# Hand-synchronised graph-attention kernel: output-side stages (sum copy, turn back, normalise, h, ELU, x load, store) moved to later points of the software pipeline, with one more peeled round

A Trainium2 kernel in raw Bass, reviewed for correctness before it was run.

## The reference

~~~python
import numpy as np
import jax
import jax.numpy as jnp
def _softmax(x, axis=-1):
    return jax.nn.softmax(x, axis=axis)
def _gelu(x):
    return jax.nn.gelu(x, approximate=True)
def _silu(x):
    return jax.nn.silu(x)
def _sigmoid(x):
    return jax.nn.sigmoid(x)
def _layernorm(x, axis=-1, eps=1e-5):
    m = jnp.mean(x, axis=axis, keepdims=True)
    v = jnp.var(x, axis=axis, keepdims=True)
    return (x - m) / jnp.sqrt(v + eps)
def _scatter_add(tgt, idx, src, axis=0):
    return tgt.at[idx].add(src)
def _segment_sum(src, seg, n):
    return jax.ops.segment_sum(src, seg, n)
kernel_name = 'mk_adj_preln_d1_adj_64_7ad53e'
def setup_inputs(seed: int = 0):
    np.random.seed(seed)
    _w = jnp.asarray
    def _rec_inputs():
        import jax
        import jax.numpy as jnp
        _gk = jax.random.key(seed)
        x = -9.806e-05 + 1 * jax.random.normal(jax.random.fold_in(_gk, 1), (8192, 64), jnp.float32)
        _a = jax.random.bernoulli(jax.random.fold_in(_gk, 2), 0.000488281, (8192, 8192))
        _a = jnp.logical_or(_a, jnp.swapaxes(_a, -1, -2))
        _a = jnp.logical_or(_a, jnp.eye(8192, dtype=bool))
        adj = _a.astype(jnp.int32)
        return x, adj
    x, adj = _rec_inputs()
    def _L0_gnn_setup():
        import jax, jax.numpy as jnp
        import numpy as np
        ALPHA = 0.2
        NEG_BIG = -9000000000000000.0
        key = jax.random.key(seed)
        k1, k2, k3, k4, k5 = jax.random.split(key, 5)
        N, M, F_in, F_out = (8192, 8192, 64, 64)
        item_embs = jax.random.normal(k1, (N, F_in), dtype=jnp.float32)
        entity_embs = jax.random.normal(k2, (M, F_in), dtype=jnp.float32)
        adj = jax.random.randint(k3, (N, M), 0, 2, dtype=jnp.int32)
        W = jax.random.normal(k4, (F_in, F_out), dtype=jnp.float32)
        a = jax.random.normal(k5, (2 * F_out, 1), dtype=jnp.float32)
        return {'item_embs': item_embs, 'entity_embs': entity_embs, 'adj': adj, 'W': W, 'a': a}
    _L0_gnn_all = _L0_gnn_setup()
    _L0_gnn_in = {k: v for k, v in _L0_gnn_all.items() if k in ('entity_embs', 'W', 'a', )}
    del _L0_gnn_all
    return {
        "x": x,
        "adj": adj,
        "L0_gnn_entity_embs": _L0_gnn_in["entity_embs"],
        "L0_gnn_W": _L0_gnn_in["W"],
        "L0_gnn_a": _L0_gnn_in["a"],
    }
def reference(x, adj, L0_gnn_entity_embs, L0_gnn_W, L0_gnn_a):
    import jax
    import jax.numpy as jnp
    def _L0_gnn_ref(item_embs, entity_embs, adj, W, a):
        import jax, jax.numpy as jnp
        import numpy as np
        ALPHA = 0.2
        NEG_BIG = -9000000000000000.0
        F_out = W.shape[1]
        Wh = item_embs @ W
        We = entity_embs @ W
        a1 = a[:F_out, 0]
        a2 = a[F_out:, 0]
        scores = (Wh @ a1)[:, None] + (We @ a2)[None, :]
        e = jnp.where(scores > 0, scores, ALPHA * scores)
        e = jnp.where(adj > 0, e, NEG_BIG)
        attention = jax.nn.softmax(e, axis=1)
        entity_emb_weighted = attention @ entity_embs
        h_prime = entity_emb_weighted + item_embs
        return jax.nn.elu(h_prime)
    h = jnp.maximum(_layernorm(x, axis=-1), 0.0)
    x = x + _L0_gnn_ref(h, L0_gnn_entity_embs, adj, L0_gnn_W, L0_gnn_a)
    return x
_drawn_inputs = setup_inputs
def setup_inputs(seed=0):
    import zlib
    import numpy as np
    out = dict(_drawn_inputs(seed))
    spreads = {}
    factors = {}
    for name, (base, spread) in spreads.items():
        noise = np.random.default_rng([zlib.crc32(name.encode()), seed]).standard_normal(out[name].shape)
        drawn = base * np.exp(spread * noise) if base else spread * noise
        out[name] = jnp.asarray(drawn.astype(out[name].dtype))
    for name, factor in factors.items():
        out[name] = (out[name] * factor).astype(out[name].dtype)
    return out
~~~

## The kernel before

This version passed the check below.

~~~python
import concourse.bass as bass
from concourse import mybir
from contextlib import ExitStack
def graph_attention_kernel(nc, x, adj, entity, W, a, out):
    F32, BF16, I32 = mybir.dt.float32, mybir.dt.bfloat16, mybir.dt.int32
    ALU = mybir.AluOpType
    ACT = mybir.ActivationFunctionType
    AX = mybir.AxisListType
    P = nc.NUM_PARTITIONS
    N, F = x.shape
    M = entity.shape[0]
    NT = N // P
    NJ = M // P
    CH = 2048
    NC = M // CH
    BLK = 1024
    NB = M // BLK
    JB = BLK // P
    BPC = CH // BLK
    FA = F + 1
    BANK = 512
    SLOPE = 0.2
    UNIT = 2.0 ** -60
    EPS = 1e-5
    LOWEST = -3.0e38
    HUGE = 2.0 ** 40
    RING = 3
    ROUNDS = NT // RING
    PEELED = 2
    with ExitStack() as es:
        def sb(name, shape, dt=F32):
            return es.enter_context(nc.sbuf_tensor(name, shape, dt))
        def ps(name, shape):
            return es.enter_context(nc.psum_tensor(name, shape, F32))
        def sem(name):
            return es.enter_context(nc.semaphore(name))
        logits = sb("logits", [P, RING, M])
        adj_buf = sb("adj_buf", [P, 2, CH], I32)
        mask_buf = sb("mask_buf", [P, 2, CH], BF16)
        relu_buf = sb("relu_buf", [P, 2, CH])
        s2_rows = sb("s2_rows", [P, M])
        ent = sb("ent", [P, NJ, FA])
        weights = sb("weights", [P, 2, JB, P])
        ident = sb("ident", [P, P])
        w_sb = sb("w_sb", [F, F])
        wT_sb = sb("wT_sb", [F, F])
        a_sb = sb("a_sb", [F, 2])
        a_wide = sb("a_wide", [F, 2, P])
        u2_wide = sb("u2_wide", [F, P])
        u1_rows = sb("u1_rows", [P, 1, F])
        mean = sb("mean", [P, NT])
        var = sb("var", [P, NT])
        stats = sb("stats", [P, NT, 3])
        row = sb("row", [P, RING, 3])
        chunk_max = sb("chunk_max", [P, RING, NC])
        row_max = sb("row_max", [P, RING])
        row_lin = sb("row_lin", [P, RING])
        row_w = sb("row_w", [P, RING])
        row_bare = sb("row_bare", [P, RING])
        sumsT_sb = sb("sumsT_sb", [FA, P])
        inv_den = sb("inv_den", [P, 1])
        full_sums = sb("full_sums", [P, FA])
        ent_sum = sb("ent_sum", [P, FA])
        ones = sb("ones", [P, P])
        x_tile = sb("x_tile", [P, RING, F])
        h_tile = sb("h_tile", [P, RING, F])
        y_tile = sb("y_tile", [P, RING, F])
        neg_tile = sb("neg_tile", [P, RING, F])
        exp_tile = sb("exp_tile", [P, RING, F])
        out_tile = sb("out_tile", [P, RING, F])
        turned = ps("turned", [P, 2, JB, P])
        sumsT = ps("sumsT", [P, RING, BANK])
        sums = ps("sums", [P, BANK])
        x_all = logits[:, 2, 0:NT * F].rearrange("p (t f) -> p t f", f=F)
        tmp_all = logits[:, 2, NT * F:2 * NT * F].rearrange("p (t f) -> p t f", f=F)
        entT = logits[0:F, 1, :]
        s1x08, rstd, shift = stats[:, :, 0], stats[:, :, 1], stats[:, :, 2]
        wT_ps, u2_ps, u1_ps = sums[0:F, 0:F], sums[0:F, P:2 * P], sums[:, 2 * P:2 * P + F]
        ent_sum_ps = sums[:, 3 * P:3 * P + FA]
        params_here, ent_here, x_all_here = sem("params_here"), sem("ent_here"), sem("x_all_here")
        adj_here = [sem("adj_here0"), sem("adj_here1")]
        x_here = [sem(f"x_here{k}") for k in range(RING)]
        stored = [sem(f"stored{k}") for k in range(RING)]
        ident_step, ones_ready = sem("ident_step"), sem("ones_ready")
        wT_turned, wT_copied, wide_ready = sem("wT_turned"), sem("wT_copied"), sem("wide_ready")
        u_done, u_copied = sem("u_done"), sem("u_copied")
        entT_turned, entT_copied = sem("entT_turned"), sem("entT_copied")
        s2_done, s2_copied = sem("s2_done"), sem("s2_copied")
        ln_step, std_ready = sem("ln_step"), sem("std_ready")
        mask_ready = [sem("mask_ready0"), sem("mask_ready1")]
        z_ready, relu_ready = sem("z_ready"), sem("relu_ready")
        row_step, shifted = sem("row_step"), sem("shifted")
        block_turned, weights_ready = sem("block_turned"), sem("weights_ready")
        block_summed, sumsT_copied = sem("block_summed"), sem("sumsT_copied")
        sums_turned, y_step = sem("sums_turned"), sem("y_step")
        ent_summed, ent_sum_copied = sem("ent_summed"), sem("ent_sum_copied")
        h_ready, y_ready, neg_ready = sem("h_ready"), sem("y_ready"), sem("neg_ready")
        exp_ready, out_step = sem("exp_ready"), sem("out_step")
        block = es.enter_context(nc.Block())
        LN_STEPS = 11
        NS = M // BANK
        ROW_STEPS = 5
        OUT_STEPS = 4
        Y_STEPS = 2
        def periods(engine, body, last):
            for t in range(PEELED * RING):
                body(t, t % RING, t // RING)
            with engine.Fori(PEELED, ROUNDS, 1) as r:
                for k in range(RING):
                    body(r * RING + k, k, r)
            for t in range(ROUNDS * RING, last):
                body(t, t % RING, t // RING)
        def known_below(t, bound):
            return isinstance(t, int) and t < bound
        def in_range(t):
            return not isinstance(t, int) or 0 <= t < NT
        @block.sync
        def _(sp):
            sp.dma_start(w_sb[:, :], W[:, :]).then_inc(params_here, 16)
            for k in range(2):
                sp.dma_start(a_sb[:, k:k + 1], a[k * F:(k + 1) * F, :]).then_inc(params_here, 16)
            sp.dma_start(ent[:, :, 0:F], entity.rearrange("(c p) f -> p c f", p=P)).then_inc(ent_here, 16)
            sp.dma_start(x_all, x.rearrange("(t p) f -> p t f", p=P)).then_inc(x_all_here, 16)
            def load_tile(t, slot, r):
                for c in range(NC):
                    q = NC // 2 * t + c // 2
                    if not known_below(t, 1) or c >= 2:
                        sp.wait_ge(mask_ready[c % 2], q)
                    sp.dma_start(adj_buf[:, c % 2, :],
                                 adj[bass.ds(t * P, P), c * CH:(c + 1) * CH]).then_inc(adj_here[c % 2], 16)
            periods(sp, load_tile, NT)
        @block.gpsimd
        def _(pool):
            pool.memset(ent[:, :, F:FA], 1.0).then_inc(ones_ready, 1)
            pool.memset(ident[:, :], 0.0).then_inc(ident_step, 1)
            pool.wait_ge(ident_step, 1)
            pool.affine_select(out=ident[:, :], in_=ident[:, :], compare_op=ALU.not_equal, fill=1.0,
                               base=0, pattern=[[-1, P]], channel_multiplier=1).then_inc(ident_step, 1)
            pool.memset(ones[:, :], 1.0).then_inc(ones_ready, 1)
            pool.wait_ge(ones_ready, 2)
            def finish(t, slot, r):
                if not known_below(t, RING):
                    pool.wait_ge(stored[slot], 16 * r)
                pool.wait_ge(neg_ready, t + 1)
                pool.tensor_tensor(out_tile[:, slot, :], y_tile[:, slot, :], neg_tile[:, slot, :],
                                   ALU.add).then_inc(out_step, 1)
                pool.wait_ge(exp_ready, t + 1)
                pool.tensor_tensor(exp_tile[:, slot, :], exp_tile[:, slot, :], ones[:, 0:F],
                                   ALU.subtract).then_inc(out_step, 1)
                pool.wait_ge(out_step, OUT_STEPS * t + 2)
                pool.tensor_tensor(out_tile[:, slot, :], out_tile[:, slot, :], exp_tile[:, slot, :],
                                   ALU.add).then_inc(out_step, 1)
                pool.wait_ge(out_step, OUT_STEPS * t + 3)
                pool.tensor_tensor(out_tile[:, slot, :], out_tile[:, slot, :], x_tile[:, slot, :],
                                   ALU.add).then_inc(out_step, 1)
            periods(pool, finish, NT)
        @block.scalar
        def _(act):
            for q in range(NS):
                act.wait_ge(entT_turned, q + 1)
                nc.scalar.activation(entT[:, q * BANK:(q + 1) * BANK],
                                     turned[0:F, q % 2, 0:BANK // P, :], ACT.Copy).then_inc(entT_copied, 1)
            act.wait_ge(ent_summed, 1)
            nc.scalar.activation(ent_sum[:, :], ent_sum_ps, ACT.Copy).then_inc(ent_sum_copied, 1)
            act.wait_ge(ln_step, 6)
            nc.scalar.activation(rstd, var[:, :], ACT.Sqrt).then_inc(std_ready, 1)
            def make_relu(t, slot, c):
                n = NC * t + c
                act.wait_ge(z_ready, n + 1)
                if not known_below(t, 1) or c >= 2:
                    act.wait_ge(shifted, n - 1)
                act.wait_ge(row_step, ROW_STEPS * t + 1)
                nc.scalar.activation(relu_buf[:, c % 2, :], logits[:, slot, c * CH:(c + 1) * CH], ACT.Relu,
                                     bias=row[:, slot, 0:1], scale=4.0).then_inc(relu_ready, 1)
            def make_mask(t, c):
                q = NC // 2 * t + c // 2
                act.wait_ge(adj_here[c % 2], 16 * (q + 1))
                if not known_below(t, 1) or c >= 2:
                    act.wait_ge(z_ready, NC * t + c - 1)
                nc.scalar.activation(mask_buf[:, c % 2, :], adj_buf[:, c % 2, :], ACT.Relu, bias=1.0,
                                     scale=-1.0).then_inc(mask_ready[c % 2], 1)
            def make_weights(t, c):
                for b in range(c * BPC, (c + 1) * BPC):
                    act.wait_ge(block_turned, NB * t + b + 1)
                    if not known_below(t, 1) or b >= 2:
                        act.wait_ge(block_summed, NB * t + b - 1)
                    nc.scalar.activation(weights[:, b % 2, :, :], turned[:, b % 2, :, :],
                                         ACT.Exp).then_inc(weights_ready, 1)
            def make_h(t, slot, r):
                act.wait_ge(x_here[slot], 16 * (r + 1))
                if not known_below(t, RING):
                    act.wait_ge(y_ready, t - RING + 1)
                act.wait_ge(row_step, ROW_STEPS * t + 1)
                nc.scalar.activation(h_tile[:, slot, :], x_tile[:, slot, :], ACT.Relu,
                                     bias=row[:, slot, 2:3], scale=row[:, slot, 1:2]).then_inc(h_ready, 1)
            def make_neg(t, slot):
                act.wait_ge(y_ready, t + 1)
                if not known_below(t, RING):
                    act.wait_ge(out_step, OUT_STEPS * (t - RING + 1))
                nc.scalar.activation(neg_tile[:, slot, :], y_tile[:, slot, :], ACT.Relu,
                                     scale=-1.0).then_inc(neg_ready, 1)
            def make_exp(t, slot):
                act.wait_ge(neg_ready, t + 1)
                nc.scalar.activation(exp_tile[:, slot, :], neg_tile[:, slot, :], ACT.Exp,
                                     scale=-1.0).then_inc(exp_ready, 1)
            def load_x(t, slot):
                if not known_below(t, RING):
                    act.wait_ge(out_step, OUT_STEPS * (t - RING + 1))
                act.dma_start(x_tile[:, slot, :], x[bass.ds(t * P, P), :]).then_inc(x_here[slot], 16)
            def store_out(t, slot):
                act.wait_ge(out_step, OUT_STEPS * (t + 1))
                act.dma_start(out[bass.ds(t * P, P), :], out_tile[:, slot, :]).then_inc(stored[slot], 16)
            def period(t, slot, r):
                before = (slot - 1) % RING
                for c in range(NC):
                    if in_range(t - 1):
                        make_relu(t - 1, before, c)
                    if c == 0 and in_range(t - 4):
                        store_out(t - 4, before)
                    if c == 1 and in_range(t):
                        make_mask(t, 3)
                    if c == 3 and in_range(t + 1):
                        make_mask(t + 1, 1)
                    if c == 0 and in_range(t - 2):
                        make_weights(t - 2, NC - 1)
                    if c > 0 and in_range(t - 1):
                        make_weights(t - 1, c - 1)
                    if c == 1 and in_range(t - 3):
                        make_neg(t - 3, slot)
                    if c == 2 and in_range(t - 3):
                        make_exp(t - 3, slot)
                    if c == 2 and in_range(t - 1):
                        make_h(t - 1, before, r if slot else r - 1)
                    if c == 3 and in_range(t):
                        load_x(t, slot)
            make_mask(0, 1)
            periods(act, period, NT + 4)
            for slot in range(RING):
                act.wait_ge(stored[slot], 16 * len(range(slot, NT, RING)))
        @block.vector
        def _(dve):
            dve.wait_ge(params_here, 48)
            for k in range(2):
                dve.tensor_copy(a_wide[:, k, :], a_sb[:, k:k + 1].to_broadcast([F, P])).then_inc(wide_ready, 1)
            dve.wait_ge(wT_turned, 1)
            dve.tensor_copy(wT_sb[:, :], wT_ps).then_inc(wT_copied, 1)
            dve.wait_ge(u_done, 2)
            dve.tensor_copy(u2_wide[:, :], u2_ps).then_inc(u_copied, 1)
            dve.tensor_copy(u1_rows[:, 0, :], u1_ps).then_inc(u_copied, 1)
            def wide(col):
                return col.rearrange("p (t o) -> p t o", o=1).to_broadcast([P, NT, F])
            dve.wait_ge(x_all_here, 16)
            dve.tensor_reduce(mean[:, :], x_all, AX.X, ALU.add).then_inc(ln_step, 1)
            dve.wait_ge(ln_step, 1)
            dve.tensor_scalar(mean[:, :], mean[:, :], 1.0 / F, None, ALU.mult).then_inc(ln_step, 1)
            dve.wait_ge(ln_step, 2)
            dve.tensor_tensor(x_all, x_all, wide(mean[:, :]), ALU.subtract).then_inc(ln_step, 1)
            dve.wait_ge(ln_step, 3)
            dve.tensor_tensor(tmp_all, x_all, x_all, ALU.mult).then_inc(ln_step, 1)
            dve.wait_ge(ln_step, 4)
            dve.tensor_reduce(var[:, :], tmp_all, AX.X, ALU.add).then_inc(ln_step, 1)
            dve.wait_ge(ln_step, 5)
            dve.tensor_scalar(var[:, :], var[:, :], 1.0 / F, EPS, ALU.mult, ALU.add).then_inc(ln_step, 1)
            for q in range(NS):
                dve.wait_ge(s2_done, q + 1)
                dve.tensor_scalar(s2_rows[:, q * BANK:(q + 1) * BANK], sumsT[:, q % RING, :], UNIT, None,
                                  ALU.mult).then_inc(s2_copied, 1)
            dve.wait_ge(std_ready, 1)
            dve.reciprocal(rstd, rstd).then_inc(ln_step, 1)
            dve.wait_ge(ln_step, 7)
            dve.scalar_tensor_tensor(out=shift, in0=mean[:, :], scalar=-1.0, in1=rstd,
                                     op0=ALU.mult, op1=ALU.mult)
            dve.tensor_tensor(tmp_all, x_all, wide(rstd), ALU.mult).then_inc(ln_step, 1)
            dve.wait_ge(ln_step, 8)
            dve.wait_ge(u_copied, 2)
            dve.scalar_tensor_tensor(out=tmp_all, in0=tmp_all, scalar=0.0,
                                     in1=u1_rows[:, :, :].to_broadcast([P, NT, F]),
                                     op0=ALU.max, op1=ALU.mult).then_inc(ln_step, 1)
            dve.wait_ge(ln_step, 9)
            dve.tensor_reduce(s1x08, tmp_all, AX.X, ALU.add).then_inc(ln_step, 1)
            dve.wait_ge(ln_step, 10)
            dve.tensor_scalar(s1x08, s1x08, 1.0 - SLOPE, None, ALU.mult).then_inc(ln_step, 1)
            dve.wait_ge(ln_step, 11)
            def make_mask(t, c):
                q = NC // 2 * t + c // 2
                dve.wait_ge(adj_here[c % 2], 16 * (q + 1))
                if not known_below(t, 1) or c >= 2:
                    dve.wait_ge(z_ready, NC * t + c - 1)
                dve.tensor_scalar(mask_buf[:, c % 2, :], adj_buf[:, c % 2, :], 0.0, None,
                                  ALU.is_le).then_inc(mask_ready[c % 2], 1)
            def await_z(t, c):
                dve.wait_ge(mask_ready[c % 2], NC // 2 * t + c // 2 + 1)
                if not known_below(t, RING):
                    dve.wait_ge(block_turned, NB * (t - RING) + BPC * (c + 1))
            def make_z(t, slot, c):
                cols = slice(c * CH, (c + 1) * CH)
                dve.tensor_tensor_reduce(out=logits[:, slot, cols], in0=s2_rows[:, cols],
                                         in1=mask_buf[:, c % 2, :], scale=SLOPE / UNIT, scalar=LOWEST,
                                         op0=ALU.subtract, op1=ALU.max,
                                         accum_out=chunk_max[:, slot, c:c + 1]).then_inc(z_ready, 1)
            def row_a(t, slot):
                if not known_below(t, RING):
                    dve.wait_ge(h_ready, t - RING + 1)
                dve.tensor_copy(row[:, slot, :], stats[:, bass.ds(t, 1), :].squeeze(1)).then_inc(row_step, 1)
                dve.wait_ge(z_ready, NC * (t + 1))
                dve.tensor_reduce(row_max[:, slot:slot + 1], chunk_max[:, slot, :], AX.X,
                                  ALU.max).then_inc(row_step, 1)
            def row_b(t, slot):
                dve.wait_ge(row_step, ROW_STEPS * t + 2)
                dve.tensor_scalar(row_lin[:, slot:slot + 1], row_max[:, slot:slot + 1], 4.0,
                                  row[:, slot, 0:1], ALU.mult, ALU.add).then_inc(row_step, 1)
                dve.tensor_scalar(row_bare[:, slot:slot + 1], row_max[:, slot:slot + 1], -0.5 * SLOPE / UNIT,
                                  HUGE, ALU.is_le, ALU.mult).then_inc(row_step, 1)
            def row_c(t, slot):
                dve.wait_ge(row_step, ROW_STEPS * t + 4)
                dve.scalar_tensor_tensor(out=row_w[:, slot:slot + 1], in0=row_lin[:, slot:slot + 1], scalar=0.0,
                                         in1=row_max[:, slot:slot + 1], op0=ALU.max,
                                         op1=ALU.add).then_inc(row_step, 1)
            def shift_logits(t, slot, c):
                dve.wait_ge(row_step, ROW_STEPS * (t + 1))
                dve.wait_ge(relu_ready, NC * t + c + 1)
                cols = slice(c * CH, (c + 1) * CH)
                dve.scalar_tensor_tensor(out=logits[:, slot, cols], in0=logits[:, slot, cols],
                                         scalar=row_w[:, slot:slot + 1], in1=relu_buf[:, c % 2, :],
                                         op0=ALU.subtract, op1=ALU.add).then_inc(shifted, 1)
            def copy_sums(t, slot):
                dve.wait_ge(block_summed, NB * (t + 1))
                if not known_below(t, 1):
                    dve.wait_ge(sums_turned, t)
                dve.tensor_copy(sumsT_sb[:, :], sumsT[0:FA, slot, 0:P]).then_inc(sumsT_copied, 1)
            def y_a(t, slot):
                dve.wait_ge(sums_turned, t + 1)
                dve.scalar_tensor_tensor(out=full_sums[:, :], in0=ent_sum[:, :], scalar=row_bare[:, slot:slot + 1],
                                         in1=sums[:, 0:FA], op0=ALU.mult, op1=ALU.add).then_inc(y_step, 1)
            def y_b(t):
                dve.wait_ge(y_step, Y_STEPS * t + 1)
                dve.reciprocal(inv_den[:, :], full_sums[:, F:FA]).then_inc(y_step, 1)
            def y_c(t, slot):
                dve.wait_ge(y_step, Y_STEPS * t + 2)
                dve.wait_ge(h_ready, t + 1)
                if not known_below(t, RING):
                    dve.wait_ge(out_step, OUT_STEPS * (t - RING + 1))
                dve.scalar_tensor_tensor(out=y_tile[:, slot, :], in0=full_sums[:, 0:F], scalar=inv_den[:, :],
                                         in1=h_tile[:, slot, :], op0=ALU.mult, op1=ALU.add).then_inc(y_ready, 1)
            def period(t, slot, r):
                before, older = (slot - 1) % RING, (slot - 2) % RING
                for c in range(NC):
                    if in_range(t):
                        if c == 3 and in_range(t + 1):
                            make_mask(t + 1, 0)
                        make_z(t, slot, c)
                    if c == 0 and in_range(t - 1):
                        row_b(t - 1, before)
                    if c == 0 and in_range(t):
                        make_mask(t, 2)
                    if c == 0 and in_range(t - 1):
                        row_c(t - 1, before)
                    if c == 1 and in_range(t - 2):
                        copy_sums(t - 2, older)
                    if c == 3 and in_range(t - 2):
                        y_b(t - 2)
                    if c < NC - 1 and in_range(t):
                        await_z(t, c + 1)
                    if c == NC - 1 and in_range(t + 1):
                        await_z(t + 1, 0)
                    if in_range(t - 1):
                        shift_logits(t - 1, before, c)
                    if c == 2 and in_range(t - 2):
                        y_a(t - 2, older)
                    if c == 3 and in_range(t - 2):
                        y_c(t - 2, older)
                if in_range(t):
                    row_a(t, slot)
            make_mask(0, 0)
            await_z(0, 0)
            dve.wait_ge(ent_sum_copied, 1)
            periods(dve, period, NT + 2)
        @block.tensor
        def _(pe):
            pe.wait_ge(params_here, 48)
            pe.wait_ge(ident_step, 2)
            pe.transpose(wT_ps, w_sb[:, :], ident[0:F, 0:F]).then_inc(wT_turned, 1)
            pe.wait_ge(ent_here, 16)
            pe.wait_ge(wide_ready, 2)
            pe.wait_ge(wT_copied, 1)
            pe.matmul(u2_ps, wT_sb[:, :], a_wide[:, 1, :], start=True, stop=True).then_inc(u_done, 1)
            pe.matmul(u1_ps, a_wide[:, 0, :], wT_sb[:, :], start=True, stop=True).then_inc(u_done, 1)
            def turn_entities(q):
                if q >= 2:
                    pe.wait_ge(entT_copied, q - 1)
                for k in range(BANK // P):
                    last = pe.transpose(turned[0:F, q % 2, k, :], ent[:, q * (BANK // P) + k, 0:F], ident[:, :])
                last.then_inc(entT_turned, 1)
            turn_entities(0)
            pe.wait_ge(u_copied, 1)
            for q in range(NS):
                if q + 1 < NS:
                    turn_entities(q + 1)
                pe.wait_ge(entT_copied, q + 1)
                if q >= RING:
                    pe.wait_ge(s2_copied, q - RING + 1)
                pe.matmul(sumsT[:, q % RING, :], u2_wide[:, :], entT[:, q * BANK:(q + 1) * BANK],
                          start=True, stop=True).then_inc(s2_done, 1)
            pe.wait_ge(u_copied, 2)
            pe.wait_ge(ones_ready, 2)
            for g in range(NJ):
                last = pe.matmul(ent_sum_ps, ones[:, :], ent[:, g, :], start=(g == 0), stop=(g == NJ - 1))
            last.then_inc(ent_summed, 1)
            pe.wait_ge(s2_copied, NS)
            def turn_block(t, slot, b):
                pe.wait_ge(shifted, NC * t + b // BPC + 1)
                if not known_below(t, 1) or b >= 2:
                    pe.wait_ge(weights_ready, NB * t + b - 1)
                for k in range(JB):
                    j = b * BLK + k * P
                    last = pe.transpose(turned[:, b % 2, k, :], logits[:, slot, j:j + P], ident[:, :])
                last.then_inc(block_turned, 1)
            def sum_block(t, slot, b):
                pe.wait_ge(weights_ready, NB * t + b + 1)
                if b == 0 and not known_below(t, RING):
                    pe.wait_ge(sumsT_copied, t - RING + 1)
                for k in range(JB):
                    g = b * JB + k
                    last = pe.matmul(sumsT[0:FA, slot, 0:P], ent[:, g, :], weights[:, b % 2, k, :],
                                     start=(g == 0), stop=(g == NJ - 1))
                last.then_inc(block_summed, 1)
            def turn_back(t):
                pe.wait_ge(sumsT_copied, t + 1)
                if not known_below(t, 1):
                    pe.wait_ge(y_step, Y_STEPS * t - 1)
                pe.transpose(sums[:, 0:FA], sumsT_sb[:, :], ident[0:FA, 0:FA]).then_inc(sums_turned, 1)
            def period(t, slot, r):
                if in_range(t):
                    turn_block(t, slot, 0)
                for b in range(NB):
                    if in_range(t):
                        if b + 1 < NB:
                            turn_block(t, slot, b + 1)
                        sum_block(t, slot, b)
                    if b == 3 and in_range(t - 1):
                        turn_back(t - 1)
            periods(pe, period, NT + 1)
_INS = ['x', 'adj', 'L0_gnn_entity_embs', 'L0_gnn_W', 'L0_gnn_a']
def kernel(**inputs):
    import numpy as _np
    import concourse.bacc as _bacc
    from concourse import mybir as _mybir
    from concourse.bass_utils import run_bass_kernel_spmd as _run
    nc = _bacc.Bacc("TRN2", target_bir_lowering=False, num_devices=1)
    arrays, args = {}, []
    for name in _INS:
        v = _np.ascontiguousarray(inputs[name])
        arrays[f"in_{name}"] = v
        args.append(nc.dram_tensor(f"in_{name}", v.shape, _mybir.dt.from_np(v.dtype), kind="ExternalInput").ap())
    args.append(nc.dram_tensor("out_0", inputs['x'].shape, _mybir.dt.float32, kind="ExternalOutput").ap())
    graph_attention_kernel(nc, *args)
    r = _run(nc, [arrays], core_ids=[0])
    return r.results[0]["out_0"]
~~~

## The change

The change relaxes the pipeline so that engines rarely stall on the end of a tile. The copy of the transposed sums moves later within its period. The normalising steps, `make_h`, the ELU pieces, the x load and the output store each run one period later, and TensorE turns the sums back after block 6 instead of block 3. Slots, rounds and tail lengths follow the new offsets, and a third round is peeled so that the rolled loop begins with every stage in steady state.

~~~diff
--- before.py
+++ after.py
@@ -25,9 +25,9 @@
     LOWEST = -3.0e38
     HUGE = 2.0 ** 40
     RING = 3
     ROUNDS = NT // RING
-    PEELED = 2
+    PEELED = 3
     with ExitStack() as es:
         def sb(name, shape, dt=F32):
             return es.enter_context(nc.sbuf_tensor(name, shape, dt))
         def ps(name, shape):
@@ -210,32 +210,32 @@
             def store_out(t, slot):
                 act.wait_ge(out_step, OUT_STEPS * (t + 1))
                 act.dma_start(out[bass.ds(t * P, P), :], out_tile[:, slot, :]).then_inc(stored[slot], 16)
             def period(t, slot, r):
-                before = (slot - 1) % RING
+                before, older = (slot - 1) % RING, (slot - 2) % RING
                 for c in range(NC):
                     if in_range(t - 1):
                         make_relu(t - 1, before, c)
-                    if c == 0 and in_range(t - 4):
-                        store_out(t - 4, before)
+                    if c == 0 and in_range(t - 5):
+                        store_out(t - 5, older)
                     if c == 1 and in_range(t):
                         make_mask(t, 3)
                     if c == 3 and in_range(t + 1):
                         make_mask(t + 1, 1)
                     if c == 0 and in_range(t - 2):
                         make_weights(t - 2, NC - 1)
                     if c > 0 and in_range(t - 1):
                         make_weights(t - 1, c - 1)
-                    if c == 1 and in_range(t - 3):
-                        make_neg(t - 3, slot)
-                    if c == 2 and in_range(t - 3):
-                        make_exp(t - 3, slot)
-                    if c == 2 and in_range(t - 1):
-                        make_h(t - 1, before, r if slot else r - 1)
-                    if c == 3 and in_range(t):
-                        load_x(t, slot)
+                    if c == 1 and in_range(t - 4):
+                        make_neg(t - 4, before)
+                    if c == 2 and in_range(t - 4):
+                        make_exp(t - 4, before)
+                    if c == 2 and in_range(t - 2):
+                        make_h(t - 2, older, r if slot > 1 else r - 1)
+                    if c == 3 and in_range(t - 1):
+                        load_x(t - 1, before)
             make_mask(0, 1)
-            periods(act, period, NT + 4)
+            periods(act, period, NT + 5)
             for slot in range(RING):
                 act.wait_ge(stored[slot], 16 * len(range(slot, NT, RING)))
         @block.vector
         def _(dve):
@@ -354,28 +354,28 @@
                     if c == 0 and in_range(t):
                         make_mask(t, 2)
                     if c == 0 and in_range(t - 1):
                         row_c(t - 1, before)
-                    if c == 1 and in_range(t - 2):
+                    if c == 2 and in_range(t - 2):
                         copy_sums(t - 2, older)
-                    if c == 3 and in_range(t - 2):
-                        y_b(t - 2)
+                    if c == 2 and in_range(t - 3):
+                        y_b(t - 3)
                     if c < NC - 1 and in_range(t):
                         await_z(t, c + 1)
                     if c == NC - 1 and in_range(t + 1):
                         await_z(t + 1, 0)
                     if in_range(t - 1):
                         shift_logits(t - 1, before, c)
-                    if c == 2 and in_range(t - 2):
-                        y_a(t - 2, older)
-                    if c == 3 and in_range(t - 2):
-                        y_c(t - 2, older)
+                    if c == 1 and in_range(t - 3):
+                        y_a(t - 3, slot)
+                    if c == 2 and in_range(t - 3):
+                        y_c(t - 3, slot)
                 if in_range(t):
                     row_a(t, slot)
             make_mask(0, 0)
             await_z(0, 0)
             dve.wait_ge(ent_sum_copied, 1)
-            periods(dve, period, NT + 2)
+            periods(dve, period, NT + 3)
         @block.tensor
         def _(pe):
             pe.wait_ge(params_here, 48)
             pe.wait_ge(ident_step, 2)
@@ -436,9 +436,9 @@
                     if in_range(t):
                         if b + 1 < NB:
                             turn_block(t, slot, b + 1)
                         sum_block(t, slot, b)
-                    if b == 3 and in_range(t - 1):
+                    if b == 6 and in_range(t - 1):
                         turn_back(t - 1)
             periods(pe, period, NT + 1)
 _INS = ['x', 'adj', 'L0_gnn_entity_embs', 'L0_gnn_W', 'L0_gnn_a']
 def kernel(**inputs):
~~~

## The check

The check is the build for the chip, then a run in the instruction-level simulator with its race detector on. The run must end, and the outputs must be finite and agree with the reference within bounds. The ways it can end:

A. it passes
B. a data race: two accesses to the same memory (SBUF, PSUM or DRAM) that nothing orders, a PSUM bank conflict among them
C. a semaphore race: a wait that different increments can meet, or an increment or clear that is not ordered with a wait and can change what the wait sees
D. deadlock or hang: instructions wait on each other for ever, whether the build finds the cycle, the simulator stops, or the run times out
E. NaN or inf turns up in an output or on the way
F. wrong values: finite, but they differ from the reference by more than the check allows
G. a read of memory that was never written or still holds another tile's data, or an access out of bounds
H. the build refuses the kernel: no space, an operand or instruction that the hardware rules do not allow, or a check of the builder such as low-precision accumulation
I. the chip stops the program with an error

## The review, before the run

Constants: NT = 64, RING = 3, ROUNDS = 21, NC = 4, NB = 8. Periods 0–8 are peeled, 9–62 are rolled, and the tail starts at 63.

**Slots and rounds.** Modulo 3, t-5 equals t-2, so `store_out(t - 5, older)` is right. t-4 equals t-1, so `make_neg` and `make_exp` with `before` are right. t-3 equals t, so `y_a` and `y_c` with `slot` are right. For `make_h(t - 2, older, r if slot > 1 else r - 1)`, slot 2 gives tile 3r in round r. Slots 1 and 0 give tiles 3r-1 and 3r-2 in round r-1. Correct.

**Tails.** ACT reaches period 68, where `store_out(63)` uses slot 0. DVE reaches 66 for `y_c(63)`, and PE reaches 64 for `turn_back(63)`. The last `make_h` (tile 63, period 65, r = 21) waits for 16·22 on `x_here[0]`, which receives 22 loads. The closing `stored` waits count every store. The first rolled trip has t = 9, so the oldest tile is 4 and no index or wait goes negative.

**Least trusted: the loop through `turn_back`, `y_a` and `copy_sums`.** In DVE period T, `y_a(T-3)` waits for `sums_turned` ≥ T-2. PE issues that turn in its period T-2, after `sum_block(T-2, 6)`. That block needs `make_weights(T-2, 3)`, at ACT period T, c = 0.
- The ACT work up to there needs `row_a(T-1)` and `shift_logits(T-2, ·)`, both in DVE period T-1. It also needs `finish(T-5)`, whose `make_exp` ran in ACT period T-1.
- The turn itself waits for `copy_sums(T-3)` and `y_a(T-4)`, at c = 2 and c = 1 of DVE period T-1.
- `copy_sums(T-2)` at c = 2 needs `sum_block(T-2, 7)`, which has weights from that same ACT step.

Every edge points backwards, so there is no cycle.

**Sums bank.** `turn_back(t)` overwrites what `y_a(t-1)` reads. `pe.wait_ge(y_step, Y_STEPS * t - 1)` equals the count right after `y_a(t-1)`, since `y_a` and `y_b` still alternate.

**`sumsT` and `sumsT_sb`.** `sum_block(t, 0)` waits for `copy_sums(t-3)`. `copy_sums(t)` waits for `turn_back(t-1)`. The three accumulation slots and `sums` are separate banks, so a transpose between blocks 6 and 7 clears no open group.

**`row_bare`, the tightest lifetime.** `row_b(t)` writes it in period t+1. `y_a(t)` now reads it at period t+3, c = 1. `row_b(t+3)` overwrites it at period t+4, c = 0. It survives, and `y_b`'s wait on `y_step` separates the two.

**`row`.** `make_h(t)` now runs in ACT period t+2. `row_a(t+3)` waits `h_ready, t - RING + 1`, that is t+1 for tile t, so the scale and bias stay intact.

**`h_tile`, `y_tile`, `neg_tile`, `exp_tile`.** `make_h(t)` waits for `y_c(t-3)`. `y_c(t)` and `make_neg(t)` wait for `finish(t-3)`. `make_exp` follows `make_neg` through `neg_ready`.

**`full_sums` and `inv_den`.** These are single buffers. `y_c(t)` at period t+3, c = 2 precedes `y_a(t+1)` at period t+4, c = 1. `row_a(t+3)` waits between them on `z_ready` from a `make_z` issued after `y_c(t)`, so DVE is past that read.

**`x_tile`.** `load_x(t)` in ACT period t+1, c = 3 waits for `finish(t-3)`. Its `make_neg` and `make_exp` stand earlier in that same ACT period, so ACT does not wait on its own future. `finish(t-3)` follows `make_h(t-3)` through `y_ready`, so both readers are done. No two loads on one `x_here` are in flight together.

**`out_tile` and `stored`.** `finish(t)` waits for `store_out(t-3)`, issued in ACT period t+2. `make_neg(t)` is at period t+4, so the store comes earlier in ACT order.

**End.** `make_neg(63)` (ACT 67) needs `y_c(63)` (DVE 66), which needs `turn_back(63)` (PE 64) and `copy_sums(63)` (DVE 65). This drains.

**Build and numerics.** No buffer, bank, dtype or arithmetic changed. Symbolic waits keep their form with other constants, and peeling only adds instructions.

Chances: A 92, B 3, C 1, D 2, E 0, F 1, G 0, H 1, I 0.
Forecast: A

## The result

The version failed with a data race.

~~~text
RaceCondition: Single-core race (core 0)
WRITE(full_sums) without proper synchronization with prior op READ(full_sums) which is DVE instruction #1502, but this WRITE is only synchronized with DVE instructions through #1501.
Prior Instruction I-2312 : DVE TensorScalarPtr wait:S[out_step]>=240 out=[dt.float32@y_tile_set+128:[[192, 128], [1, 64]]] in=[dt.float32@full_sums_set:[[65, 128], [1, 64]], dt.float32@inv_den_set:[[1, 128], [1, 1]], dt.float32@h_tile_set+128:[[192, 128], [1, 64]]] op0=AluOpType.mult reverse0=False op1=AluOpType.add reverse1=False apply_transpose=False is_tensor_scalar_addr=False is_scalar_tensor_tensor=True is_tensor_tensor_scan=False negate_second_output=False  update:S[y_ready]++1
Current Instruction I-2314 : DVE TensorScalarPtr wait:S[sums_turned]>=64 out=[dt.float32@full_sums_set:[[65, 128], [1, 65]]] in=[dt.float32@ent_sum_set:[[65, 128], [1, 65]], dt.float32@row_bare_set:[[3, 128], [1, 1]], dt.float32@sums_set:[[512, 128], [1, 65]]] op0=AluOpType.mult reverse0=False op1=AluOpType.add reverse1=False apply_transpose=False is_tensor_scalar_addr=False is_scalar_tensor_tensor=True is_tensor_tensor_scan=False negate_second_output=False  update:S[y_step]++1
~~~

## The repair

A later version passed the same check. Against the failing version:

~~~diff
--- before.py
+++ after.py
@@ -330,6 +330,8 @@
                 dve.tensor_copy(sumsT_sb[:, :], sumsT[0:FA, slot, 0:P]).then_inc(sumsT_copied, 1)
             def y_a(t, slot):
                 dve.wait_ge(sums_turned, t + 1)
+                if not known_below(t, 1):
+                    dve.wait_ge(y_ready, t)
                 dve.scalar_tensor_tensor(out=full_sums[:, :], in0=ent_sum[:, :], scalar=row_bare[:, slot:slot + 1],
                                          in1=sums[:, 0:FA], op0=ALU.mult, op1=ALU.add).then_inc(y_step, 1)
             def y_b(t):
~~~

## Why

**The two instructions.** The waits in the message name the tiles.
- The prior operation waits for `out_step` ≥ 240. In `y_c` the bound is `OUT_STEPS * (t - RING + 1)`, so 4·(t − 2) = 240 and t = 62. The output `y_tile_set+128` is slot 2, and 62 % 3 = 2.
- The current operation waits for `sums_turned` ≥ 64. In `y_a` the bound is `t + 1`, so t = 63.

`full_sums` is a single buffer. `y_a(63)` overwrites it and `y_c(62)` reads it, both on VectorE. Nothing shows that the read has finished when the write may start. Position in the queue did not count: the checker wants a wait that covers the earlier instruction.

**What ordered them before the change.** `y_c(62)` stood in DVE period 64 at c = 3, and `copy_sums(63)` in period 65 at c = 1. `turn_back(63)` waits for `sumsT_copied` ≥ 64, and `y_a(63)` waits for that turn. Its wait therefore covered `copy_sums(63)`, a DVE instruction later than `y_c(62)`. The same link held for every tile, without any line that names `y_c`.

**What the change did.** `copy_sums(t - 2)` moved to c = 2 and `y_c(t - 3)` now stands at c = 2 of the same period, further down the body. In period 65 the order is `copy_sums(63)`, `y_b(62)`, `y_c(62)`. The copy now precedes the read, so `sums_turned` no longer covers it.
- `turn_back(63)` also waits for `y_step` ≥ 2·63 − 1 = 125, which is `y_a(62)`.
- `y_c(62)` itself waited for `y_step` ≥ 126, which is `y_b(62)`.

That makes `y_b(62)`, the VectorE operation just before `y_c(62)`, the last one known to be complete. This fits "only synchronized with DVE instructions through #1501", with the read as #1502.

**Why only the last pair.**
- Through period 63, `row_a` waits on `z_ready` for the `make_z` at c = 3, which follows that period's `y_c`.
- `y_c(61)` is in period 64, where `row_a` no longer runs. `shift_logits(63, ..., 3)` follows it, and `turn_block(63, slot, 7)` waits for `shifted` ≥ 256. On TensorE that precedes `turn_back(62)`, so `y_a(62)` is covered.
- In period 65 both `in_range(t)` and `in_range(t - 1)` are false. There is no `make_z`, no `row_a` and no `shift_logits`. In TensorE period 64 there is no `turn_block`. Neither cover exists, and the next VectorE operation after `y_c(62)` is `y_a(63)`, in period 66.

**The repair.** The added lines in `y_a` are `dve.wait_ge(y_ready, t)` and its guard for tile 0. `y_c` increments `y_ready` once per tile, so the count t means that `y_c(t - 1)` has completed. This is a real order between reader and writer, not a silenced check. It cannot deadlock, because `y_c(t - 1)` always stands earlier in the same queue. `inv_den` is covered as well: `y_b(63)` waits for `y_a(63)`, which now follows `y_c(62)`. The diff contains nothing else, so the other moves, tail lengths and `PEELED = 3` stay as they were and passed with it.

**Not settled.** The evidence does not identify I-2313, between the two named instructions. That earlier tiles are safe without the new wait rests on the code and on the message naming this pair; no run isolates it.

## On a chip

Harm on a chip is not shown: if `y_a(63)` wrote before `y_c(62)` had finished reading, the rows of tile 62 would be wrong, but `y_a(63)` must also wait for a TensorE transpose, which may or may not leave the read enough time, since the transpose does not wait for `y_c(62)`. The Trainium skill's page "VectorE: DVE Perf Modes" measures stale data only for a same-engine read after a write without a semaphore; it gives no measurement for a write after a read, so the missing order is certain from the code and its effect is not.

## The review in hindsight

The review went to the right buffer and closed it with a line that does not exist for the failing tile: "`row_a(t+3)` waits between them on `z_ready` from a `make_z` issued after `y_c(t)`, so DVE is past that read." It assumed that `row_a(t+3)` runs for every t. The body says `if in_range(t):` before `row_a(t, slot)`, and for t = 62 the tile would be 65 while NT is 64.

The tail was checked for period counts, the counts of the last waits and draining ("This drains."), not for the orders the steady-state arguments relied on. Writing out DVE periods 65 and 66 as far as `y_a(63)` would have left five operations: `y_a(62)`, `copy_sums(63)`, `y_b(62)`, `y_c(62)`, `y_a(63)`. No wait there covers `y_c(62)` before `y_a(63)` writes. The former protection, `copy_sums(t+1)` standing after `y_c(t)`, was not looked for, so its reversal within c = 2 went unnoticed.

The slot arithmetic and the judgement that there is no deadlock held: the moved stages passed once the wait was added.

## What to carry to other kernels

When a stage of a software pipeline moves, find the waits that ordered its single buffers by accident, and check whether the moved instruction now stands on the other side of the one that carried the order. Repeat each reuse argument for the last tiles with every `in_range` guard evaluated, since a wait that belongs to a later tile vanishes in the tail. Two VectorE operations on the same bytes, at least one of them a write, need a wait or an explicit drain that covers the first; here a wait on the reader's own semaphore did it for every tile.
